# A change to a kernel

A Trainium2 kernel in raw Bass. Each change is traced through the code before it is run; then its result is given, and at the end why.

## The inputs

From the reference program:

~~~python
kernel_name = 'mk_conv_attn_hybrid_d2_conv_nhwc128_r2_5cfb89'
~~~

The reference program's inputs, by name, type and shape:

~~~text
x: float32 [2, 32, 32, 64]
L0_conv_norm1_g: float32 [64]
L0_conv_norm1_b: float32 [64]
L0_conv_qkv_w: float32 [64, 192]
L0_conv_qkv_b: float32 [192]
L0_conv_rpb: float32 [4, 13, 13]
L0_conv_proj_w: float32 [64, 64]
L0_conv_proj_b: float32 [64]
L0_conv_norm2_g: float32 [64]
L0_conv_norm2_b: float32 [64]
L0_conv_fc1_w: float32 [64, 256]
L0_conv_fc1_b: float32 [256]
L0_conv_fc2_w: float32 [256, 64]
L0_conv_fc2_b: float32 [64]
L1_attn_Wq: float32 [64, 512]
L1_attn_Wk: float32 [64, 512]
L1_attn_Wv: float32 [64, 512]
L1_attn_Wu: float32 [512, 64]
L1_attn_bu: float32 [64]
L1_ffn_ffn_w1: float32 [33, 19, 64, 256]
L1_ffn_ffn_b1: float32 [33, 19, 256]
L1_ffn_ffn_w2: float32 [33, 19, 256, 64]
L1_ffn_ffn_b2: float32 [33, 19, 64]
L1_ffn_wq: float32 [33, 19, 64, 64]
L1_ffn_wk: float32 [33, 19, 64, 64]
L1_ffn_wv: float32 [33, 19, 64, 64]
L1_ffn_wo: float32 [33, 19, 64, 64]
L1_ffn_attn_mask: bool [33, 19]
L1_ffn_ffn_mask: bool [33, 19]
~~~

## The kernel

This version passes the check below. Parts that the changes do not touch are left out, as marked.

~~~python
from contextlib import ExitStack
import numpy as np
import concourse.bass as bass
from concourse import mybir
F32 = mybir.dt.float32
F16 = mybir.dt.float16
I32 = mybir.dt.int32
U8 = mybir.dt.uint8
ALU = mybir.AluOpType
ACT = mybir.ActivationFunctionType
AX = mybir.AxisListType
P = 128
B, HH, WW, C = 2, 32, 32, 64
TOK = HH * WW
NT = TOK // P
BLK = 512
NB = TOK // BLK
EPS = 1e-5
NEG = -1e30
NH0, WIN = 4, 7
# ... lines 21 to 24 left out
NTILE = B * NT
UN0 = NTILE * NH0
NH1 = 8
NPAIR = NH1 // 2
QT = BLK // P
NG = B * NPAIR * NB
UNITS = NG * NT
# ... lines 32 to 35 left out
LN = 6
# ... lines 37 to 44 left out
def key_chunks(t):
    first, rows, kind = window_keys(t)
    at, n = first * WW, rows * WW
    out = []
    while n > 0:
# ... lines 50 to 52 left out
        at, n = at + k, n - k
    return out
VTILES = [(WW + P * j, min(P, TOK - WW - P * j)) for j in range(NT)] + [(0, P), (P, 3 * WW)]
LAG_SUM, LAG_DRAIN, LAG_PROJ, LAG_WEIGH = 6, 7, 8, 9
# ... lines 57 to 60 left out
AHEAD, LAG_VAL = 11, 2
Y_PHASE, PIECE_PHASE, SHIFT_PHASE = 2, 4, 6
def build(nc, a, out):
    ctx = ExitStack()
    with ctx:
        def sb(name, shape, dt=F32):
            return ctx.enter_context(nc.sbuf_tensor(name, shape, dt))
        def sem(name):
            return ctx.enter_context(nc.semaphore(name))
        PS = ctx.enter_context(nc.psum_tensor("PS", [P, 8, 512], F32))
# ... lines 71 to 88 left out
        fb1 = sb("fb1", [P, 2])
# ... lines 90 to 95 left out
        mix = sb("mix", [P, NPAIR, 2, C])
        wqk = sb("wqk", [P, 2, NH1, 2, C], F16)
        xall = sb("xall", [P, B * NT, C])
# ... lines 99 to 113 left out
        most = sb("most", [P, 2, QT, 2, 2])
# ... lines 115 to 161 left out
        G0 = [part_of_PT(2, TOK), prob[:, 0:2, :]]
        xT = part_of_PT(B, TOK)[0:C + 1]
        V0 = part_of_PT(B, NT + 2, NH0, 32)
        wT = part_of_PT(3, NPAIR, 2, C)
# ... lines 166 to 176 left out
        consts_made = sem("consts_made")
# ... lines 178 to 187 left out
        def core(name):
            return {k: sem(f"{name}_{k}") for k in
                    ("scored", "biased", "maxed", "exped", "inverted", "scaled", "lo_turned", "hi_turned",
                     "lo_drained", "hi_drained", "out_summed", "out_drained", "y_filled", "y_drained")}
        c0 = core("nat")
        side_filled = sem("side_filled")
        side_drained = {"act": sem("side_drained_by_scalar"), "dve": sem("side_drained_by_vector")}
# ... lines 195 to 198 left out
        biased = sem("nat_residual_biased")
        summed = sem("nat_heads_summed")
        attended = sem("nat_residual_made")
        c1 = {k: sem(f"glob_{k}") for k in
              ("tried", "tried_max", "scored", "exped", "out_summed", "out_drained", "y_filled", "y_drained")}
        most_joined = sem("glob_most_joined")
# ... lines 205 to 210 stand in the diff
        piece_filled = sem("glob_piece_filled")
        piece_high = sem("glob_piece_high_made")
        piece_drained = sem("glob_piece_drained")
        weighed = sem("glob_weighed")
# ... lines 215 to 242 left out
        def plan(img, what, banks, who):
            for n, bank in enumerate(banks):
                SIDE.append(((what, img, n), bank, who[n]))
        for img in range(B):
            plan(img, "x", ((0, 1), (2, 3))[img], ("act", "dve"))
            plan(img, "q", (2, 3), ("dve", "dve"))
            plan(img, "k", ((0, 1), (2, 3))[img], ("dve", "dve"))
            plan(img, "v", (2, 3), ("dve", "dve"))
        plan(0, "wT", (2, 3, 2), ("dve",) * 3)
# ... lines 252 to 259 stand in the diff
        split = [key for key, _, _ in SIDE if key[0] in "qka"]
        def side_bank(key):
            return PS[:, SIDE[order[key]][1], :]
        def side_wait(e, key):
            n = order[key]
            who = SIDE[n][2]
# ... lines 266 to 277 stand in the diff
            nf = e.alloc_register("fed")
            nu = e.alloc_register("updates")
            for r in (na, nf, nu):
                e.reg_mov(r, 0)
# ... lines 282 to 322 left out
                r = start - i + WIN - 1
                part = slice(WW * di, WW * (di + 1))
                emit(di, copy(tabs[kind][part, :, start - first:start - first + WIN, :], toff[:, :, r:r + WIN, :], *args))
        def group(g):
# ... lines 327 to 333 stand in the diff
            return PS[:, 6 + (g + 1) % 2, :]
# ... lines 335 to 342 stand in the diff
            bu, bg = base(n), base(ngroups)
            def score(u):
                g, lane, qt = u // GRP, u % 2, (u % GRP) // 2
# ... lines 346 to 348 left out
                for part in range(2):
                    for j in range(NB):
                        mm = pe.matmul(scores2[u % 2][:, j * BLK:(j + 1) * BLK], qS[:, part, lane, q0:q0 + P],
                                       kS[:, lane, j * BLK:(j + 1) * BLK], start=(part == 0), stop=(part == 1))
                mm.then_inc(s["scored"], 1)
            def turn(u):
                pe.wait_ge(s["scaled"], bu + (u + 1))
                for half, bank, filled, drained in ((0, LO, "lo_turned", "lo_drained"),
# ... lines 357 to 363 left out
                    tr.then_inc(s[filled], 1)
# ... lines 365 to 393 left out
        def _(pe):
            def fill(key, mms):
                n = order[key]
                before = [m for m in range(n) if SIDE[m][1] == SIDE[n][1]]
                if before:
                    side_wait(pe, SIDE[before[-1]][0])
                mms(side_bank(key)).then_inc(side_filled, 1)
            def turn_norm(what, img, k, twice=False, blocks=range(NB)):
                pe.wait_ge(normed, k)
                for blk in blocks:
                    def tr(bank):
                        for j in range(QT):
                            t = blk * QT + j
                            n, src = (P, V[:, img * NT + t, :]) if twice else (C, xn[:, (k - 1) % 2, t, :])
                            m = pe.transpose(bank[0:n, j * P:(j + 1) * P], src, ident[:, :])
                        return m
                    fill((what, img, blk), tr)
            def queries_keys(what, img):
                w = wqk0[:, "qk".index(what)].rearrange("c h l d -> c (h l d)")
                for blk in range(NB):
                    if what == "q":
                        side_wait(pe, ("x", img, blk))
                    fill((what, img, blk), lambda bank: pe.matmul(
                        bank, w, xT[:, img, blk * BLK:(blk + 1) * BLK],
                        start=True, stop=True))
            def value_tiles(img):
                for n, tiles in enumerate((range(NT), range(NT, NT + 2))):
                    def go(bank):
                        for m, j in enumerate(tiles):
                            t0, k = VTILES[j]
                            mm = pe.matmul(bank[0:k, m * C:(m + 1) * C], xT[:, img, t0:t0 + k], wqkv[:, 2, :],
# ... lines 425 to 434 stand in the diff
                def go(bank):
                    for t in tiles:
                        for half in range(2):
                            mm = pe.matmul(bank[:, t * C:(t + 1) * C], G0[img][:, half, t * P:(t + 1) * P],
                                           fc2[:, half, :], start=(half == 0), stop=(half == 1))
# ... lines 440 to 445 stand in the diff
                    go(side_bank(("mlp", img, 0)))
            def turn_weights(n):
                def go(bank):
                    for pair in range(NPAIR):
                        m = pe.transpose(bank[:, pair * P:(pair + 1) * P],
                                         w1[:, n, 2 * pair:2 * pair + 2, :].rearrange("p h c -> p (h c)"), ident[:, :])
                    return m
                fill(("wT", 0, n), go)
            def mix_weights(lane):
                rows = slice(C * lane, C * lane + C)
                for n in range(2):
                    side_wait(pe, ("wT", 0, n))
                def go(bank):
                    for pair in range(NPAIR):
                        m = pe.matmul(bank[:, pair * C:(pair + 1) * C],
                                      wT[rows, 0, pair].rearrange("p a c -> p (a c)"), wT[rows, 1, pair, 0, :],
                                      start=True, stop=True)
                    return m
                fill(("mix", 0, lane), go)
            def fold_values():
                side_wait(pe, ("wT", 0, 2))
                def go(bank):
                    for pair in range(NPAIR):
                        for lane in range(2):
                            rows = slice(C * lane, C * lane + C)
                            m = pe.matmul(bank[rows, pair * C:(pair + 1) * C], wT[rows, 2, pair, 0, :],
                                          wu0[rows, pair, :], start=True, stop=True)
                    return m
                fill(("wu", 0, 0), go)
# ... lines 475 to 496 left out
            def nat_score(u):
                T, h = u // NH0, u % NH0
                img, t = T // NT, T % NT
                first, rows, kind = window_keys(t)
                if u >= 2:
                    pe.wait_ge(c0["biased"], u - 1)
                if u == UN0 // B:
                    side_wait(pe, ("k", 1, 0))
                    side_wait(pe, ("k", 1, 1))
                keep_busy(PS[:, u % 2, :])
                hr = slice(32 * h, 32 * h + 32)
                for part in range(2):
                    mm = pe.matmul(PS[:, u % 2, 0:rows * WW], q0S[hr, img, part, t * P:(t + 1) * P],
                                   k0S[hr, img, first * WW:(first + rows) * WW],
                                   start=(part == 0), stop=(part == 1))
                mm.then_inc(c0["scored"], 1)
            def nat_turn(u):
                pe.wait_ge(c0["exped"], u + 1)
                half = ("lo", "hi")[u % 2]
                bank = (LO, HI)[u % 2]
                if u >= 2:
                    pe.wait_ge(c0[half + "_drained"], u // 2)
                keep_busy(bank)
                for n, (_, k, _) in enumerate(key_chunks(u // NH0 % NT)):
                    tr = pe.transpose(bank[:, n * P:(n + 1) * P], prob[:, u % 3, n * P:(n + 1) * P], ident[:, :])
                tr.then_inc(c0[half + "_turned"], 1)
            def nat_values(T):
                for half in ("lo", "hi"):
                    pe.wait_ge(c0[half + "_drained"], NH0 // 2 * (T + 1))
                if T == NT:
                    side_wait(pe, ("v", 1, 1))
                if T >= 1:
                    pe.wait_ge(c0["out_drained"], T)
                chunks = key_chunks(T % NT)
                for n, (_, k, slot) in enumerate(chunks):
                    for h in range(NH0):
                        mm = pe.matmul(OB[32 * h:32 * h + 32, 0:P], V0[0:k, T // NT, slot, h, :],
                                       PT0[0:k, (T * NH0 + h) % (2 * NH0), n, :],
                                       start=(n == 0), stop=(n == len(chunks) - 1))
                mm.then_inc(c0["out_summed"], 1)
            def nat_project(T):
                if T:
                    pe.wait_ge(c0["y_drained"], T)
                pe.wait_ge(c0["out_drained"], T + 1)
                pe.matmul(YB[:, 0:NH0 * C + NH0], OT0[:, T % 2, :], pw0[:, :], start=True, stop=True)\
                  .then_inc(c0["y_filled"], 1)
            def project(n, bank):
                g, lane = PIECES[n]
                _, pair, blk, _ = group(g)
                for part in range(2):
# ... lines 547 to 600 stand in the diff
                qt, half = u // 2, u % 2
                if a:
                    pe.wait_ge(c1["tried_max"], a)
                if u == 0:
                    pe.wait_ge(piece_drained, 2 * (g + 1))
                q0 = toks.start + qt * P
                k0 = img * TOK + half * BLK
                for lane, keys in enumerate((aS, aH)):
                    rows = slice(C * lane, C * lane + C)
                    mm = pe.matmul(PS[:, 2 + lane, :], qS[rows, 0, lane, q0:q0 + P], keys[rows, k0:k0 + BLK],
                                   start=True, stop=True)
                mm.then_inc(c1["tried"], 1)
            def scores(t):
                g, kt = divmod(t, NT)
                img, _, _, toks = group(g)
                if kt == 0:
# ... lines 617 to 624 stand in the diff
                        mm = pe.matmul(PS[:, score_banks(t) + lane, :], aS[:, k0:k0 + P], qS[:, part, lane, toks],
                                       start=(part == 0), stop=(part == 1))
                mm.then_inc(c1["scored"], 1)
            def glob_values(v):
                g, kt = divmod(v, NT)
                img = group(g)[0]
# ... lines 631 to 640 stand in the diff
                    if g == (ROW_T + 3) // NT:
                        pe.wait_ge(control_ready, 1)
                    if g >= 2:
                        pe.wait_ge(c1["y_drained"], 2 * (g - 1))
                for lane in range(2):
                    cols = slice(C * lane, C * lane + C)
                    mm = pe.matmul(PS[cols, 6 + g % 2, :], V[:, img * NT + kt, cols], PT[:, g % 2, lane, kt, :],
                                   start=(kt == 0), stop=(kt == NT - 1))
                if kt == NT - 1:
                    mm.then_inc(c1["out_summed"], 1)
            def head_outputs(g, half):
                pair = group(g)[1]
                if half == 0:
                    pe.wait_ge(c1["out_drained"], g + 1)
                else:
                    pe.wait_ge(c1["y_drained"], 2 * g + 1)
# ... lines 657 to 661 left out
                mm.then_inc(c1["y_filled"], 1)
            def turn_shift(g):
                pe.wait_ge(shift_made, g + 1)
                pe.wait_ge(piece_drained, min(2 * (g + 3), 2 * NG))
                if g >= 2:
                    pe.wait_ge(c1["y_drained"], 2 * (g - 1))
# ... lines 668 to 673 left out
            def turn_state(blk, bank):
                which = ("lo", "hi")[blk % 2]
                for j in range(QT):
                    m = pe.transpose(bank[0:C, j * P:(j + 1) * P], xn[:, blk // NB, (blk % NB) * QT + j, :], ident[:, :])
# ... lines 678 to 683 stand in the diff
                    scores(t)
                if 0 <= t + AHEAD < UNITS:
                    try_scores(t + AHEAD)
                if 0 <= t - LAG_VAL < UNITS:
                    glob_values(t - LAG_VAL)
# ... lines 689 to 720 stand in the diff
                if t == STATE_T:
                    pe.wait_ge(normed, 3 * B + 1)
                    pe.wait_ge(shift_drained, 2 * (STATE_T // NT + 2))
                    turn_state(0, small_bank(STATE_T // NT))
# ... lines 725 to 727 left out
                if t == ROW_T:
                    pe.wait_ge(shift_drained, 2 * (ROW_T // NT + 2))
# ... lines 730 to 814 left out
        def act_attention(act, s, base, ngroups):
            n = GRP * ngroups
            bu, bg = base(n), base(ngroups)
            for i in range(n + LAG_YD):
                if i < n:
# ... lines 820 to 822 left out
                    act.activation(prob[:, i % 3, :], scores2[i % 2], ACT.Exp, bias=negm[:, i % 4:i % 4 + 1],
                                   scale=1.0, accum_out=rsum[:, i % 4:i % 4 + 1]).then_inc(s["exped"], 1)
# ... lines 825 to 835 left out
        def _(act):
# ... lines 837 to 851 left out
            def drain(key, out, func, **kw):
                act.wait_ge(side_filled, order[key] + 1)
                n = out.shape[0]
                ins = act.activation(out, side_bank(key)[0:n, :], func, **kw)
                ins.then_inc(*((side_high, 1) if key in split else (side_drained["act"], 1)))
            def drain_x(img, what, col):
                dst = xT[0:C, img, :] if what == "x" else yT[img]
                drain((what, img, 0), dst[:, 0:BLK], ACT.Identity, scale=norm[:, col:col + 1],
                      bias=norm[:, col + 1:col + 2])
# ... lines 861 to 866 left out
            def drain_h(img, blk):
                for half in range(2):
                    drain(("h", img, 2 * blk + half), G0[img][:, half, blk * BLK:(blk + 1) * BLK], ACT.Gelu,
                          bias=fb1[:, half:half + 1], scale=1.0)
            def drain_a(img, blocks=range(NB)):
                for blk in blocks:
                    key = ("a", img, blk)
# ... lines 874 to 891 left out
            def high_part(piece, bank, scales=(None, 1.0 / C), made=piece_high):
                what, lane, blk = piece
                if what == "v":
                    half = QT // 2
                    ins = act.activation(V[:, blk * QT:blk * QT + half, :],
                                         bank[:, 0:half * P].rearrange("p (t c) -> p t c", t=half), ACT.Copy)
                else:
                    dst = kS[:, lane] if what == "k" else qS[:, 0, lane]
                    ins = act.activation(dst[:, blk * BLK:(blk + 1) * BLK], bank, ACT.Copy,
                                         scale=scales["kq".index(what)])
                ins.then_inc(made, 1)
            def high_query(n, bank):
                g, lane = PIECES[n]
                act.wait_ge(piece_filled, n + 1)
                act.activation(qS[:, 0, lane, group(g)[3]], bank, ACT.Copy, scale=1.0 / C).then_inc(piece_high, 1)
# ... lines 907 to 912 left out
            for i in range(UN0 + LAG_DRAIN - NH0 + 1):
                if i < UN0:
# ... lines 915 to 919 left out
                    act.activation(prob[:, i % 3, 0:w], sbias[:, i % 3, 0:w], ACT.Exp,
                                   bias=negm[:, i % 4:i % 4 + 1], scale=-1.0).then_inc(c0["exped"], 1)
                u = i - 2
                if 0 <= u < UN0 and u % 2 == 0:
                    act.wait_ge(c0["lo_turned"], u // 2 + 1)
                    nat_drain(act.activation, ACT.Copy, LO, u).then_inc(c0["lo_drained"], 1)
                if i >= LAG_DRAIN and (i - LAG_DRAIN) % NH0 == 0:
                    T = (i - LAG_DRAIN) // NH0
                    act.wait_ge(c0["out_summed"], T + 1)
                    act.activation(OT0[:, T % 2, :], OB[:, 0:P], ACT.Copy).then_inc(c0["out_drained"], 1)
                if i == at_step["x", 1][1]:
                    drain_x(1, "x", 0)
# ... lines 932 to 939 left out
                if i == at_step["wu", 0][1]:
                    drain_values()
                if i == at_step["y", 0][1]:
                    drain_x(0, "y", 2)
                if i == at_step["h", 0][1]:
                    drain_h(0, 0)
                if i == at_step["H", 0][1]:
# ... lines 947 to 955 stand in the diff
            for t in STEPS:
                g, phase = divmod(t, NT)
                if 0 <= t < UNITS:
                    act.wait_ge(c1["scored"], t + 1)
                    b0 = score_banks(t)
                    act.activation(PT[:, g % 2, :, phase, :], PS[:, b0:b0 + 2, :], ACT.Exp).then_inc(c1["exped"], 1)
                if 1 <= g <= NG and phase == 1:
                    act.wait_ge(c1["out_summed"], g)
# ... lines 964 to 984 stand in the diff
                    drain_a(1, (1,))
                if t == STATE_T:
                    drain_state(0, small_bank(STATE_T // NT))
# ... lines 988 to 995 left out
            def attend(na, step, slot):
# ... lines 997 to 999 left out
                twice = ws[:, :, :].rearrange("c n (o d) -> c n o d", o=1).to_broadcast([C, 3, 2, C])
                for rows in (slice(0, C), slice(C, P)):
                    act.activation(wsS[rows, 0], twice, ACT.Copy).then_inc(routed_high, 1)
# ... lines 1003 to 1006 left out
                act.wait_ge(c2["y_drained"], base(N2["y"]) + N2["y"])
            def feed(nf, step, slot):
# ... lines 1009 to 1019 left out
                for two, bank in enumerate((LO, HI)):
                    act.wait_ge(ffn_out_filled, act.snap(nf * 2) + (two + 1))
                    act.activation(aT[:, 2 * two * BLK:(2 * two + 1) * BLK], bank[0:C, :], ACT.Identity,
                                   bias=b2s[0:C, 0:1], scale=1.0).then_inc(rf["lo_drained"], 1)
            scan(act, attend, feed, None)
        @block.gpsimd
        def _(pool):
# ... lines 1027 to 1079 left out
            def split_weights():
                side_wait(pool, ("mix", 0, 1))
                twice = mix[:, :, :, :].rearrange("p n l (o c) -> p (n l) o c", o=1).to_broadcast([P, NH1, 2, C])
# ... lines 1083 to 1131 left out
        def _(dve):
# ... lines 1133 to 1136 left out
            def moment(k, x, n):
# ... lines 1138 to 1153 left out
            def moments(k, x):
                for n in range(LN):
                    moment(k, x, n)
# ... lines 1157 to 1167 left out
            def filled(key):
                dve.wait_ge(side_filled, order[key] + 1)
                return side_bank(key)
            def tiles_of(img):
                return slice(img * NT, (img + 1) * NT)
            def drain_x(img, what, col):
                bank = filled((what, img, 1))
                dst = xT[0:C, img, :] if what == "x" else yT[img]
                dve.tensor_scalar(dst[:, BLK:TOK], bank[0:C, :], norm[:, col:col + 1], norm[:, col + 1:col + 2],
                                  ALU.mult, ALU.add).then_inc(side_drained["dve"], 1)
# ... lines 1178 to 1199 left out
            def low_part(piece, bank, scales=(None, 1.0 / C), done=piece_drained):
                what, lane, blk = piece
                toks = slice(blk * BLK, (blk + 1) * BLK)
                if what == "v":
                    half = QT // 2
# ... lines 1205 to 1213 left out
            def weigh_heads(T):
# ... lines 1215 to 1219 left out
                dve.tensor_tensor(yh[:, T % YH], YB[:, 0:NH0 * C].rearrange("p (h c) -> p h c", h=NH0),
                                  rinv0[:, T % 2, :].rearrange("p (h o) -> p h o", o=1).to_broadcast([P, NH0, C]),
                                  ALU.mult).then_inc(c0["y_drained"], 1)
            def add_mlp(img):
# ... lines 1224 to 1226 left out
                dve.tensor_tensor(x1, xb[:, tiles_of(img), :], bank.rearrange("p (t c) -> p t c", t=NT), ALU.add)\
                   .then_inc(side_drained["dve"], 1)
                side_wait(dve, ("mlp", img, 0))
                dve.tensor_tensor(x2[:, tiles_of(img), :], x1, rows(bu1[:, :]), ALU.add).then_inc(biased, 1)
            def drain_a(img, blocks=range(NB)):
                for blk in blocks:
                    toks = slice(img * TOK + blk * BLK, img * TOK + (blk + 1) * BLK)
                    dve.tensor_tensor(aS[C:P, toks], split_bank(("a", img, blk))[C:P, :], aH[C:P, toks], ALU.subtract)\
                       .then_inc(side_drained["dve"], 1)
            def centre_weights(n):
                bank = filled(("wT", 0, n)).rearrange("p (m c) -> p m c", c=C)
                dve.tensor_copy(wT0[:, n, :], bank[:, :, 0]).then_inc(weights_first, 1)
                dve.wait_ge(weights_first, n + 1)
                dve.tensor_tensor(wT[:, n].rearrange("p n a c -> p (n a) c"), bank, bc(wT0[:, n, :], 2 * NPAIR), ALU.subtract)\
                   .then_inc(side_drained["dve"], 1)
            def low_query(n, bank):
                g, lane = PIECES[n]
                toks = group(g)[3]
# ... lines 1245 to 1250 stand in the diff
            dve.wait_ge(bias_expanded, 1)
            dve.wait_ge(consts_made, 2)
            n = NH0 * REL
            for bank in range(4):
                j0, k = 9 * bank, min(9, WW - 9 * bank)
                last = dve.tensor_tensor(tall[:, :, j0:j0 + k].rearrange("p n j -> p j n"),
                                         PS[0:WW, 4 + bank, 0:k * n].rearrange("p (j n) -> p j n", n=n),
# ... lines 1258 to 1261 left out
            drain_x(0, "x", 0)
# ... lines 1263 to 1266 left out
            dve.tensor_reduce(low_rows[:, :], second, AX.XY, ALU.add, negate=True).then_inc(low_rows_made, 1)
# ... lines 1268 to 1270 left out
            dve.wait_ge(consts_made, 3)
# ... lines 1272 to 1276 left out
            for i in range(UN0 + LAG_WEIGH - NH0 + 1):
                if i == (NT - 1) * NH0:
                    dve.wait_ge(last_table_made, ROWS)
                if i < UN0:
                    _, nrows, kind = window_keys(i // NH0 % NT)
# ... lines 1282 to 1285 left out
                    dve.tensor_tensor_reduce(sbias[:, i % 3, 0:w], PS[:, i % 2, 0:w],
                                             tabs[kind][:, i % NH0, :, :].rearrange("p a b -> p (a b)"),
                                             1.0, -3 * NEG, ALU.add, ALU.min, negm[:, i % 4:i % 4 + 1])\
                       .then_inc(c0["biased"], 1)
                u = i - 2
                if 0 <= u < UN0 and u % 2 == 1:
                    dve.wait_ge(c0["hi_turned"], u // 2 + 1)
                    nat_drain(dve.tensor_copy, None, HI, u).then_inc(c0["hi_drained"], 1)
# ... lines 1294 to 1299 left out
                if i == at_step["x", 1][1]:
                    drain_x(1, "x", 0)
                if i == at_step["q", 1][1]:
                    drain_q(1)
                if i == at_step["k", 1][1]:
                    drain_k(1)
                if i == at_step["v", 1][1]:
                    drain_v(1)
                if i == at_step["wT", 0][1]:
                    centre_weights(0)
                    centre_weights(1)
                if i == at_step["wk", 0][1]:
# ... lines 1312 to 1319 stand in the diff
                    drain_x(0, "y", 2)
                if i == at_step["mlp", 0][1]:
                    add_mlp(0)
                if 0 < i - at_step["mlp", 0][1] <= LN // 2:
                    for n in range(2):
                        moment(4, xall[:, tiles_of(0), :], 2 * (i - at_step["mlp", 0][1] - 1) + n)
                if i == LN3_STEP:
# ... lines 1327 to 1340 stand in the diff
                                  most[:, g % 2, :, 1, :], ALU.min).then_inc(most_joined, 1)
                dve.wait_ge(most_joined, g + 1)
                dve.tensor_scalar(shift16[:, g % 2], most2[:, g % 2], 1.0 / KEYC, None, ALU.mult).then_inc(shift_made, 1)
            def weigh_outputs(g, half):
                dve.wait_ge(c1["y_filled"], 2 * g + half + 1)
                qts = slice(2 * half, 2 * half + 2)
# ... lines 1347 to 1349 left out
                dve.wait_ge(weighed, 4 * g + half + 1)
                dve.tensor_tensor(yw[:, qts], y[:, :, :, 0:C],
                                  w.rearrange("p t (l o) -> p t l o", o=1).to_broadcast([P, 2, 2, C]), ALU.mult)\
                   .then_inc(c1["y_drained"], 1)
            def add_outputs(g):
                img, _, blk, _ = group(g)
                part = x2[:, blk * QT:(blk + 1) * QT, :]
                dve.wait_ge(biased, 2 + img)
                dve.wait_ge(c1["y_drained"], 2 * g + 2)
                dve.tensor_tensor(part, part, yw[:, :, 0, :], ALU.add).then_inc(weighed, 1)
                dve.wait_ge(weighed, 4 * g + 3)
                dve.tensor_tensor(part, part, yw[:, :, 1, :], ALU.add).then_inc(weighed, 1)
# ... lines 1362 to 1416 left out
            def drain_state(img, bank):
                dve.wait_ge(r3["hi_filled"], img + 1)
                dve.tensor_copy(aT[:, img * TOK + BLK:(img + 1) * TOK], bank[0:C, :]).then_inc(r3["hi_drained"], 1)
            for t in STEPS:
                g, phase = divmod(t, NT)
# ... lines 1422 to 1432 stand in the diff
                    drain_a(1, (0,))
                if t == INPUT_T + 2:
                    drain_a(1, (1,))
# ... lines 1436 to 1440 left out
                if 0 <= t + AHEAD < UNITS:
                    greatest(t + AHEAD)
                if phase == PIECE_PHASE and 0 <= g + 1 < NG:
                    join_greatest(g + 1)
                if 1 <= g <= NG and phase == PIECE_PHASE + 1:
# ... lines 1446 to 1459 stand in the diff
                    key_table(t - KEY_T)
                if t == STATE_MOMENT_T:
                    dve.wait_ge(weighed, 4 * NG // B)
                if 0 <= t - STATE_MOMENT_T < LN:
                    moment(3 * B + 1, x2[:, tiles_of(0), :], t - STATE_MOMENT_T)
                if t == STATE_DIVIDE_T:
                    divide(3 * B + 1)
            dve.wait_ge(weighed, 4 * NG)
# ... lines 1468 to 1476 left out
            def attend(na, step, slot):
# ... lines 1478 to 1480 left out
                twice = ws[:, :, :].rearrange("c n (o d) -> c n o d", o=1).to_broadcast([C, 3, 2, C])
# ... lines 1482 to 1517 left out
        def _(sp):
# ... lines 1519 to 1590 left out
~~~

## The check

Each version is built for the chip and then run in the instruction-level simulator with its race detector on. The run must end, and the outputs must be finite and agree with the reference within bounds. A version can fail by a data race, a semaphore race, a deadlock, NaN or inf, wrong values, a read of memory that it has not written, or a refusal by the build. The simulator fills memory that was never written with NaN and refuses most reads of bytes that still belong to an earlier tile. The race detector takes semaphore waits and drains, with what follows from them, as order. Queue order serves between TensorE's matmuls and transposes, except in the row-tile case below; on another engine it does not order a compute instruction's write after an earlier compute instruction's read, whatever the distance. It also counts as data races, when nothing orders them, two engines on one PSUM bank and 32-partition quadrant, reads included; two matmuls from different row tiles of one tiling mode into one bank and quadrant; and two Pool instructions in which different Q7 cores both read or both write the same 16 partitions, the cores being counted from each operand's start partition. A wait on an engine's compute instruction covers its earlier compute instructions. Most reads of SBUF or PSUM bytes last written under another tensor's name are refused, padding included.

## Change 1, to the kernel above

~~~diff
--- before.py
+++ after.py
@@ -205,6 +205,7 @@
         shift_made = sem("glob_shift_made")
         shift_filled = sem("glob_shift_filled")
         shift_drained = sem("glob_shift_drained")
+        gelu_made = sem("glob_gelu_made")
         weights_loaded = sem("glob_weights_loaded")
         weights_split = sem("glob_weights_split")
         weights_first = sem("glob_weights_first")
@@ -252,8 +253,8 @@
         plan(0, "mix", (3, 2), ("act",) * 2)
         plan(0, "wu", (3,), ("act",))
         for img in range(B):
-            plan(img, "y", ((2, 3), (6, 7))[img], ("act", "dve"))
-            plan(img, "h", ((2, 3, 2, 3), (0, 1, 4, 5))[img], ("act",) * 4)
+            plan(img, "y", ((2, 3), (7, 7))[img], ("act", "dve"))
+            plan(img, "h", ((2, 3, 2, 3), (7, 6, 6, 6))[img], ("act", ("act", "dve")[img], "act", "act"))
             plan(img, "mlp", ((3,), (7,))[img], ("dve",))
             plan(img, "a", ((2, 3), (7, 7))[img], ("dve", "dve"))
         order = {key: n for n, (key, _, _) in enumerate(SIDE)}
@@ -266,12 +267,13 @@
             e.wait_ge(side_drained[who], sum(w == who for _, _, w in SIDE[:n + 1]))
         at_step = {("x", 1): (9, 10), ("q", 1): (12, 13), ("k", 1): (15, 16), ("v", 1): (19, 20),
                    ("wT", 0): (24, 25), ("wk", 0): (27, 28), ("mix", 0): (30, 31), ("wu", 0): (33, 34),
-                   ("y", 0): (47, 48), ("h", 0): (49, 50), ("H", 0): (51, 52), ("mlp", 0): (53, 57),
-                   ("a", 0): (63, 64)}
-        PIECE_STEPS = (65, 66)
+                   ("y", 0): (45, 46), ("h", 0): (47, 48), ("H", 0): (49, 50), ("mlp", 0): (51, 53),
+                   ("a", 0): (59, 60)}
+        PIECE_STEPS = ((61, 62), (65, 66), (67, 68))
+        TRY_STEP, STEP0 = 63, -5
         LN1_STEP = 1
         SUM_STEP = 39
-        LN2_STEP, LN3_STEP = SUM_STEP + LN + 1, at_step["mlp", 0][1] + LN // 2 + 2
+        LN2_STEP, LN3_STEP = SUM_STEP + LN // 2 + 2, at_step["mlp", 0][1] + LN // 2 + 2
         def scan(e, attend, feed, after, ahead=None):
             word = e.alloc_register("word")
             na = e.alloc_register("attended")
@@ -327,7 +329,7 @@
             img, pair, b = g // (NPAIR * NB), g // NB % NPAIR, g % NB
             return img, pair, img * NB + b, slice(g % 4 * BLK, (g % 4 + 1) * BLK)
         PIECES = [(g, lane) for g in range(NG) for lane in range(2)]
-        STEPS = range(-AHEAD, UNITS + 6)
+        STEPS = range(STEP0, UNITS + 6)
         def score_banks(t):
             return (0, 4)[t % 2]
         def small_bank(g):
@@ -335,8 +337,8 @@
         ROUTED = [(what, lane, b) for what in ("k", "q") for lane in range(2) for b in range(NB)]
         ROUTED += [("v", None, b) for b in range(NB)]
         N_SPLIT, N_FSPLIT = 4 + len(ROUTED), 2 + B * NB
-        MOMENT_T, DIVIDE_T, TURN_T, HIDDEN_T = -10, -8, -7, -6
-        MLP_T, MOMENT2_T, DIVIDE2_T, INPUT_T, KEY_T = 7, 9, 14, 23, 27
+        MOMENT_T, DIVIDE_T, TURN_T, HIDDEN_T, GELU_T = -2, 5, 7, (9, 15, 16, 17), 18
+        MLP_T, MOMENT2_T, DIVIDE2_T, INPUT_T, KEY_T = 23, 26, 33, 39, 45
         STATE_MOMENT_T, STATE_DIVIDE_T, STATE_T, ROW_T = 70, 77, 79, 87
         def pe_attention(pe, s, base, ngroups, y_of):
             n = GRP * ngroups
@@ -425,10 +427,11 @@
                                            start=True, stop=True)
                         return mm
                     fill(("v", img, n), go)
-            def hidden(img, blk):
-                side_wait(pe, ("y", img, blk))
-                for half in range(2):
-                    fill(("h", img, 2 * blk + half), lambda bank: pe.matmul(
+            def hidden(img, parts):
+                for n in parts:
+                    blk, half = n // 2, n % 2
+                    side_wait(pe, ("y", img, blk))
+                    fill(("h", img, n), lambda bank: pe.matmul(
                         bank, fc1[:, half * P:(half + 1) * P], yT[img][:, blk * BLK:(blk + 1) * BLK],
                         start=True, stop=True))
             def mlp(img, tiles):
@@ -440,6 +443,8 @@
                     return mm
                 if tiles[0] == 0:
                     side_wait(pe, ("h", img, 3))
+                    if img:
+                        pe.wait_ge(gelu_made, 1)
                 if tiles[-1] == NT - 1:
                     go(side_bank(("mlp", img, 0))).then_inc(side_filled, 1)
                 else:
@@ -547,54 +552,6 @@
                     m = pe.matmul(bank, wqk[:, part, pair * 2 + lane, :, :].rearrange("p a c -> p (a c)"),
                                   aS[:, blk * BLK:(blk + 1) * BLK], start=(part == 0), stop=(part == 1))
                 m.then_inc(piece_filled, 1)
-            pe.wait_ge(consts_made, 3)
-            nat_score(0)
-            nat_score(1)
-            for i in range(UN0 + LAG_PROJ - NH0 + 1):
-                if i + 2 < UN0:
-                    nat_score(i + 2)
-                if 1 <= i <= UN0:
-                    nat_turn(i - 1)
-                if i >= LAG_SUM and (i - LAG_SUM) % NH0 == 0 and (i - LAG_SUM) // NH0 < NTILE:
-                    nat_values((i - LAG_SUM) // NH0)
-                if i >= LAG_PROJ and (i - LAG_PROJ) % NH0 == 0:
-                    nat_project((i - LAG_PROJ) // NH0)
-                if i == at_step["x", 1][0]:
-                    turn_norm("x", 1, 2)
-                if i == at_step["q", 1][0]:
-                    queries_keys("q", 1)
-                if i == at_step["k", 1][0]:
-                    queries_keys("k", 1)
-                if i == at_step["v", 1][0]:
-                    value_tiles(1)
-                if i == at_step["wT", 0][0]:
-                    pe.wait_ge(weights_loaded, 16 * 8)
-                    turn_weights(0)
-                    turn_weights(1)
-                if i == at_step["wk", 0][0]:
-                    turn_weights(2)
-                    mix_weights(0)
-                if i == at_step["mix", 0][0]:
-                    mix_weights(1)
-                if i == at_step["wu", 0][0]:
-                    fold_values()
-                if i == at_step["y", 0][0]:
-                    turn_norm("y", 0, 3)
-                if i == at_step["h", 0][0]:
-                    hidden(0, 0)
-                if i == at_step["H", 0][0]:
-                    hidden(0, 1)
-                if 0 <= i - at_step["mlp", 0][0] < NT // 2:
-                    mlp(0, range(2 * (i - at_step["mlp", 0][0]), 2 * (i - at_step["mlp", 0][0]) + 2))
-                if i == at_step["a", 0][0]:
-                    turn_norm("a", 0, 4, twice=True)
-                if i == PIECE_STEPS[0]:
-                    pe.wait_ge(weights_split, 1)
-                    pe.wait_ge(c0["biased"], UN0)
-                    side_wait(pe, ("a", 0, 0))
-                    side_wait(pe, ("a", 0, 1))
-                    for n in range(2):
-                        project(n, PS[:, n, :])
             def try_scores(a):
                 g, u = divmod(a, NT)
                 img, _, _, toks = group(g)
@@ -617,8 +574,6 @@
                     pe.wait_ge(shift_drained, 2 * (g + 1))
                 if t >= 2:
                     pe.wait_ge(c1["exped"], t - 1)
-                if t == 0:
-                    side_wait(pe, ("h", 1, 3))
                 k0 = img * TOK + kt * P
                 for part in range(2):
                     for lane in range(2):
@@ -631,10 +586,9 @@
                 pe.wait_ge(c1["exped"], v + 1)
                 if kt == 0:
                     pe.wait_ge(piece_drained, min(2 * (g + 3), 2 * NG))
-                    if g == 1:
-                        side_wait(pe, ("mlp", 1, 0))
-                    if g == 3:
-                        side_wait(pe, ("a", 1, 1))
+                    for key, at in ((("h", 1, 0), 1), (("h", 1, 3), 2), (("mlp", 1, 0), 3), (("a", 1, 1), 5)):
+                        if g == at:
+                            side_wait(pe, key)
                     if g == (STATE_T + 3) // NT:
                         pe.wait_ge(r3["lo_drained"], 1)
                         pe.wait_ge(r3["hi_drained"], 1)
@@ -678,6 +632,60 @@
                 m.then_inc(r3[which + "_filled"], 1)
             def show_row(bank=YB):
                 pe.transpose(bank[0:1, 0:C], aT[:, 0:1], ident[0:C, 0:C]).then_inc(row_turned, 1)
+            pe.wait_ge(consts_made, 3)
+            nat_score(0)
+            nat_score(1)
+            for i in range(UN0 + LAG_PROJ - NH0 + 1):
+                if i + 2 < UN0:
+                    nat_score(i + 2)
+                if 1 <= i <= UN0:
+                    nat_turn(i - 1)
+                if i >= LAG_SUM and (i - LAG_SUM) % NH0 == 0 and (i - LAG_SUM) // NH0 < NTILE:
+                    nat_values((i - LAG_SUM) // NH0)
+                if i >= LAG_PROJ and (i - LAG_PROJ) % NH0 == 0:
+                    nat_project((i - LAG_PROJ) // NH0)
+                if i == at_step["x", 1][0]:
+                    turn_norm("x", 1, 2)
+                if i == at_step["q", 1][0]:
+                    queries_keys("q", 1)
+                if i == at_step["k", 1][0]:
+                    queries_keys("k", 1)
+                if i == at_step["v", 1][0]:
+                    value_tiles(1)
+                if i == at_step["wT", 0][0]:
+                    pe.wait_ge(weights_loaded, 16 * 8)
+                    turn_weights(0)
+                    turn_weights(1)
+                if i == at_step["wk", 0][0]:
+                    turn_weights(2)
+                    mix_weights(0)
+                if i == at_step["mix", 0][0]:
+                    mix_weights(1)
+                if i == at_step["wu", 0][0]:
+                    fold_values()
+                if i == at_step["y", 0][0]:
+                    turn_norm("y", 0, 3)
+                if i == at_step["h", 0][0]:
+                    hidden(0, (0, 1))
+                if i == at_step["H", 0][0]:
+                    hidden(0, (2, 3))
+                if 0 <= i - at_step["mlp", 0][0] < 2:
+                    mlp(0, range(4 * (i - at_step["mlp", 0][0]), 4 * (i - at_step["mlp", 0][0]) + 4))
+                if i == at_step["a", 0][0]:
+                    turn_norm("a", 0, 4, twice=True)
+                for x, (at, _) in enumerate(PIECE_STEPS):
+                    if i == at:
+                        if x == 0:
+                            pe.wait_ge(weights_split, 1)
+                            side_wait(pe, ("a", 0, 0))
+                            side_wait(pe, ("a", 0, 1))
+                        else:
+                            pe.wait_ge(c0["biased"], UN0)
+                            pe.wait_ge(piece_drained, 2 * x)
+                        for lane in range(2):
+                            project(2 * x + lane, PS[:, (2, 0, 0)[x] + lane, :])
+                if TRY_STEP <= i:
+                    try_scores(i - TRY_STEP)
             for t in STEPS:
                 g, phase = divmod(t, NT)
                 if 0 <= t < UNITS:
@@ -689,32 +697,27 @@
                 if 1 <= g <= NG and phase in (Y_PHASE, Y_PHASE + 1):
                     head_outputs(g - 1, phase - Y_PHASE)
                 n = 2 * (g + 3) + phase - PIECE_PHASE
-                if phase in (PIECE_PHASE, PIECE_PHASE + 1) and 4 <= n < 2 * NG:
+                if phase in (PIECE_PHASE, PIECE_PHASE + 1) and 6 <= n < 2 * NG:
                     pe.wait_ge(piece_drained, n)
                     if g >= 1:
                         pe.wait_ge(c1["y_drained"], 2 * g)
-                    if g == -1:
-                        side_wait(pe, ("y", 1, 1))
                     project(n, small_bank(g))
                 if phase == SHIFT_PHASE and 0 <= g + 1 < NG:
+                    if g < 0:
+                        pe.wait_ge(c0["out_drained"], NTILE)
+                        pe.wait_ge(c0["y_drained"], NTILE)
                     turn_shift(g + 1)
-                if t == -AHEAD + 2:
-                    for n in (2, 3):
-                        pe.wait_ge(piece_drained, n)
-                        project(n, PS[:, n - 2, :])
+                if t in (TURN_T, HIDDEN_T[1], MLP_T, INPUT_T):
+                    pe.wait_ge(shift_drained, 2 * (t // NT + 2))
                 if t == TURN_T:
-                    pe.wait_ge(c0["out_drained"], NTILE)
-                    pe.wait_ge(c0["y_drained"], NTILE)
-                    turn_norm("y", 1, 5)
-                if t == HIDDEN_T:
-                    pe.wait_ge(piece_drained, 4)
-                    hidden(1, 0)
-                    hidden(1, 1)
+                    turn_norm("y", 1, 5, blocks=(0,))
+                if t == TURN_T + 1:
+                    turn_norm("y", 1, 5, blocks=(1,))
+                if t in HIDDEN_T:
+                    hidden(1, (HIDDEN_T.index(t),))
                 if t == MLP_T:
-                    pe.wait_ge(shift_drained, 2 * (MLP_T // NT + 2))
                     mlp(1, range(NT))
                 if t == INPUT_T:
-                    pe.wait_ge(shift_drained, 2 * (INPUT_T // NT + 2))
                     turn_norm("a", 1, 6, twice=True, blocks=(0,))
                 if t == INPUT_T + 1:
                     turn_norm("a", 1, 6, twice=True, blocks=(1,))
@@ -947,9 +950,10 @@
                     drain_h(0, 1)
                 if i == at_step["a", 0][1]:
                     drain_a(0)
-                if i == PIECE_STEPS[1]:
-                    for n in range(2):
-                        high_query(n, PS[:, n, :])
+                for x, (_, at) in enumerate(PIECE_STEPS):
+                    if i == at:
+                        for lane in range(2):
+                            high_query(2 * x + lane, PS[:, (2, 0, 0)[x] + lane, :])
             def drain_state(img, bank):
                 act.wait_ge(r3["lo_filled"], img + 1)
                 act.activation(aT[:, img * TOK:img * TOK + BLK], bank[0:C, :], ACT.Copy).then_inc(r3["lo_drained"], 1)
@@ -964,21 +968,23 @@
                     act.activation(OT[:, (g - 1) % 2, :], PS[:, 6 + (g - 1) % 2, :], ACT.Copy)\
                        .then_inc(c1["out_drained"], 1)
                 n = 2 * (g + 3) + phase - PIECE_PHASE
-                if phase in (PIECE_PHASE, PIECE_PHASE + 1) and 4 <= n < 2 * NG:
+                if phase in (PIECE_PHASE, PIECE_PHASE + 1) and 6 <= n < 2 * NG:
                     high_query(n, small_bank(g))
                 if phase == SHIFT_PHASE and 0 <= g + 1 < NG:
                     act.wait_ge(shift_filled, g + 2)
                     for lane in range(2):
                         act.activation(qS[0:1, 0, lane, group(g + 1)[3]], small_bank(g)[C * lane:C * lane + 1, :],
                                        ACT.Copy).then_inc(shift_drained, 1)
-                if t == -AHEAD + 2:
-                    for n in (2, 3):
-                        high_query(n, PS[:, n - 2, :])
                 if t == TURN_T:
                     drain_x(1, "y", 2)
-                if t == HIDDEN_T:
-                    drain_h(1, 0)
-                    drain_h(1, 1)
+                if t in HIDDEN_T and t != HIDDEN_T[1]:
+                    n = HIDDEN_T.index(t)
+                    drain(("h", 1, n), G0[1][:, n % 2, n // 2 * BLK:(n // 2 + 1) * BLK], ACT.Identity,
+                          bias=fb1[:, n % 2:n % 2 + 1], scale=1.0)
+                if t == GELU_T:
+                    side_wait(act, ("h", 1, 1))
+                    side_wait(act, ("h", 1, 3))
+                    act.activation(G0[1], G0[1], ACT.Gelu).then_inc(gelu_made, 1)
                 if t == INPUT_T:
                     drain_a(1, (0,))
                 if t == INPUT_T + 1:
@@ -1245,6 +1251,11 @@
                 dve.wait_ge(piece_high, n + 1)
                 dve.scalar_tensor_tensor(qS[:, 1, lane, toks], bank, 1.0 / C, qS[:, 0, lane, toks],
                                          ALU.mult, ALU.subtract).then_inc(piece_drained, 1)
+            def greatest(a):
+                g, u = divmod(a, NT)
+                dve.wait_ge(c1["tried"], a + 1)
+                dve.tensor_reduce(most[:, g % 2, u // 2, u % 2, :], PS[:, 2:4, :], AX.X, ALU.max, negate=True)\
+                   .then_inc(c1["tried_max"], 1)
             dve.wait_ge(x_loaded[0], 16)
             moments(1, xall[:, tiles_of(0), :])
             divide(1)
@@ -1312,8 +1323,9 @@
                     centre_weights(2)
                 if i == SUM_STEP:
                     dve.wait_ge(attended, NT)
-                if 0 < i - SUM_STEP <= LN:
-                    moment(3, xall[:, tiles_of(0), :], i - SUM_STEP - 1)
+                if 0 < i - SUM_STEP <= LN // 2:
+                    for n in range(2):
+                        moment(3, xall[:, tiles_of(0), :], 2 * (i - SUM_STEP - 1) + n)
                 if i == LN2_STEP:
                     divide(3)
                 if i == at_step["y", 0][1]:
@@ -1327,14 +1339,12 @@
                     divide(4, twice=True)
                 if i == at_step["a", 0][1]:
                     drain_a(0)
-                if i == PIECE_STEPS[1]:
-                    for n in range(2):
-                        low_query(n, PS[:, n, :])
-            def greatest(a):
-                g, u = divmod(a, NT)
-                dve.wait_ge(c1["tried"], a + 1)
-                dve.tensor_reduce(most[:, g % 2, u // 2, u % 2, :], PS[:, 2:4, :], AX.X, ALU.max, negate=True)\
-                   .then_inc(c1["tried_max"], 1)
+                for x, (_, at) in enumerate(PIECE_STEPS):
+                    if i == at:
+                        for lane in range(2):
+                            low_query(2 * x + lane, PS[:, (2, 0, 0)[x] + lane, :])
+                if TRY_STEP <= i:
+                    greatest(i - TRY_STEP)
             def join_greatest(g):
                 dve.wait_ge(c1["tried_max"], NT * (g + 1))
                 dve.tensor_tensor(most2[:, g % 2].rearrange("p l q -> p q l"), most[:, g % 2, :, 0, :],
@@ -1422,11 +1432,13 @@
                 if 1 <= g <= NG and phase in (Y_PHASE + 1, Y_PHASE + 2):
                     weigh_outputs(g - 1, phase - Y_PHASE - 1)
                 n = 2 * (g + 3) + phase - PIECE_PHASE - 1
-                if phase in (PIECE_PHASE + 1, PIECE_PHASE + 2) and 4 <= n < 2 * NG:
+                if phase in (PIECE_PHASE + 1, PIECE_PHASE + 2) and 6 <= n < 2 * NG:
                     low_query(n, small_bank(g))
-                if t == -AHEAD + 3:
-                    for n in (2, 3):
-                        low_query(n, PS[:, n - 2, :])
+                if t == TURN_T + 2:
+                    drain_x(1, "y", 2)
+                if t == HIDDEN_T[1] + 1:
+                    dve.tensor_scalar(G0[1][:, 1, 0:BLK], filled(("h", 1, 1)), fb1[:, 1:2], None, ALU.add)\
+                       .then_inc(side_drained["dve"], 1)
                 if t == MLP_T + 1:
                     add_mlp(1)
                 if t == INPUT_T + 1:
@@ -1446,14 +1458,12 @@
                     add_outputs(g - 1)
                 if t == MOMENT_T:
                     dve.wait_ge(attended, NTILE)
-                    moments(5, xall[:, tiles_of(1), :])
+                if 0 <= t - MOMENT_T < LN:
+                    moment(5, xall[:, tiles_of(1), :], t - MOMENT_T)
                 if t == DIVIDE_T:
                     divide(5)
-                if t == TURN_T:
-                    drain_x(1, "y", 2)
-                if 0 <= t - MOMENT2_T < LN // 2:
-                    for n in range(2):
-                        moment(6, xall[:, tiles_of(1), :], 2 * (t - MOMENT2_T) + n)
+                if 0 <= t - MOMENT2_T < LN:
+                    moment(6, xall[:, tiles_of(1), :], t - MOMENT2_T)
                 if t == DIVIDE2_T:
                     divide(6, twice=True)
                 if 0 <= t - KEY_T < 7:
~~~

### Trace

1. The diff, hunk by hunk.
 - A semaphore `gelu_made` is added.
 - `plan` moves image 1's "y" to bank 7 twice and "h" to banks 7, 6, 6, 6, with "h" 1 drained by dve.
 - `at_step` entries move earlier. `PIECE_STEPS` becomes three pairs, and `TRY_STEP, STEP0 = 63, -5` is new. `LN2_STEP` changes.
 - `STEPS` starts at -5 instead of -11. `MOMENT_T` through `KEY_T` move.
 - `hidden` takes a list of parts, and `mlp` waits on `gelu_made`.
 - The PE natural loop moves below the helper definitions. It gains three piece rounds (banks 2-3, 0-1, 0-1) and `try_scores(i - TRY_STEP)`.
 - `scores` loses its wait on ("h", 1, 3). `glob_values` gains side waits at g = 1, 2, 3, 5.
 - The PE step loop moves projections, y, h, mlp and a.
 - ScalarE gets the piece rounds, Identity drains for "h" of image 1, and one in-place Gelu over `G0[1]`.
 - VectorE gets `greatest` earlier in the text, piece rounds, `greatest(i - TRY_STEP)` in its natural loop, the y drain, one "h" drain, and respread moments.

2. Step constants. `NT` = 1024/128 = 8, `NTILE` = 16, `UN0` = 64, `NG` = 2*4*2 = 16 and `UNITS` = 128. In the three-part pieces, n = 2x + lane gives 0..5. In the step loop n = 2(g+3) + phase - 4. At g = -1 and phase 4 or 5, n = 4 or 5, which the bound `6 <= n` now excludes. At g = 0, n = 6 or 7. Every piece is produced once on PE, ScalarE and VectorE.

3. Does the first piece collide with the "a" transposes in banks 2 and 3? PE does `side_wait(pe, ("a", 0, 0))` and the same for block 1 before `project(lane, PS[:, 2 + lane, :])`. Both "a" drains are therefore complete. Pieces 2 and 3 go to banks 0 and 1 behind `c0["biased"], UN0`, which covers the last natural read of those banks, and behind `piece_drained, 2`. Pieces 4 and 5 wait for `piece_drained, 4`. These closings hold.

4. Does the first try overwrite piece 0? `try_scores(0)` at i = 63 has u = 0 and waits `piece_drained, 2*(0+1)` = 2. Both reads of banks 2 and 3 are finished by then. Operand `qS` of group 0 is written by that time as well.

5. First main-loop scores. `scores(0)` writes banks 0 and 1, whose last users are pieces 4 and 5. `try_scores(8)`, with g = 1, waits `piece_drained, 4`, and `try_scores(16)`, at t = 5, waits for 6. `scores` at kt == 0 has no wait of its own for pieces 4 and 5. The printed `project(n, ...)` for n = 6 comes later. The printed wait in `scores` is `shift_drained, 2*(g+1)`, and `turn_shift(0)` at t = -2 waits `piece_drained, min(2*3, 32)` = 6. PE passes that before t = 0, so banks 0 and 1 are free.

6. Image 1's "h" path. ("h", 1, 0) at t = 9 uses bank 7, and parts 1 to 3 at t = 15, 16, 17 use bank 6. Each `fill` waits for the preceding user of its bank in `SIDE`. `glob_values(8)`, which starts group 1 in bank 7, runs at t = 10 and waits ("h", 1, 0). Group 2 in bank 6 starts at v = 16, at t = 18, and waits ("h", 1, 3). The drains of ("h", 1, 0..3) are ScalarE, VectorE, ScalarE, ScalarE. The in-place Gelu waits both ("h", 1, 1) and ("h", 1, 3), which covers both engines' writes. The mlp at t = 23 waits `gelu_made, 1`. The `ACT.Gelu` form reads and writes SBUF, which is legal.

7. Image 1's "y" transposes go to bank 7 at t = 7 and 8. At t = 7, g = 0, so the added wait is `shift_drained, 4`. The shift for group 1 used `small_bank(0)` = bank 7, and it is drained by then. The second block's `fill` waits for ScalarE's drain of block 0. VectorE drains it at t = 9. That closes too.

8. Trip counts of the tries, engine by engine. PE's natural loop is `range(UN0 + LAG_PROJ - NH0 + 1)` = `range(64 + 8 - 4 + 1)` = 0..68. With `if TRY_STEP <= i: try_scores(i - TRY_STEP)` it issues tries 0..5. The PE step loop begins at t = -5, so `try_scores(t + AHEAD)` begins with try 6. Each try 0..127 is issued once.

9. VectorE's natural loop is `range(UN0 + LAG_WEIGH - NH0 + 1)` = `range(64 + 9 - 4 + 1)` = 0..69. With `if TRY_STEP <= i: greatest(i - TRY_STEP)` it issues greatest 0..6. The step loop at t = -5 then issues `greatest(-5 + 11)` = `greatest(6)` again. The printed guards hold no upper bound that removes the extra trip.

10. Does the extra `greatest(6)` at i = 69 deadlock? It waits `c1["tried"], 7`. PE issues try 6 at t = -5 after `tried_max >= 6`, which greatest 0..5 at i = 63..68 supply. At t = -5 phase is 3, so no printed wait there needs later VectorE work. The wait is met and `tried_max` becomes 7.

11. Is the repeat harmless? PE at t = -4 reaches `try_scores(7)`, which waits only `tried_max, 7` because u = 7 is not 0. The first `greatest(6)` satisfies that. PE then writes `PS[:, 2, :]` and `PS[:, 3, :]`. The repeat on VectorE waits `tried, 7`, already met by try 6, and reads `PS[:, 2:4, :]`. Nothing orders the repeat's read against try 7's write. PE's wait covers instructions up to the first `greatest(6)`, and the repeat comes after it. The Trainium skill's PSUM page says a TensorE write and a VectorE read on one bank and quadrant at once raise a collision.

12. Does the surplus heal? After the repeat, `tried_max` is 8 before `greatest(7)` has run. `try_scores(8)` waits for 8, so it too is free to overwrite banks 2 and 3 before `greatest(7)` reads them; its `piece_drained, 4` wait was met earlier. Every later try is one release ahead: try a+1 needs a+1 counts, and those exist after `greatest(a-1)`. The hazard recurs through the remaining tries, apart from waits that happen to order some of them.

13. Weighing. The piece banks, the Gelu and the side banks close on printed waits. The seventh `greatest` of VectorE's natural loop does not close. It blocks nothing, and it leaves a PSUM read of banks 2 and 3 unordered with PE's next write. Altered maxima might change values as well, but the detector meets the unordered pair first. The forecast is a data race at try 7 against the repeated `greatest(6)`.

Verdict before the run: it fails with a data race (chance of passing: 4 in 100).

### Result

The version deadlocked.

~~~text
DeadlockException: Deadlock detected!
simulate(): machine quiescent with 30 timeline(s) still parked — deadlock:
  core 0 I-1178: parked on SemWait { wait: SyncWait { sync_type: semaphore, id: 144, ant_name: Some("glob_tried_max"), wait_mode: sem_ge_imm, wait_value: Some(6), wait_reg: None }, receive_overhead_ns: 29 }
  core 0 I-4155: parked on SemWait { wait: SyncWait { sync_type: semaphore, id: 153, ant_name: Some("glob_shift_filled"), wait_mode: sem_ge_imm, wait_value: Some(1), wait_reg: None }, receive_overhead_ns: 8 }
[cut]
~~~

## Trying a fix

I-1178 waits for `glob_tried_max` 6, which fits PE's `try_scores(6)` at t = -5; I-4155 waits for `glob_shift_filled` 1, ScalarE's at t = -2. The message is cut there. ScalarE's natural loop is range(64 + 7 - 4 + 1), so i ends at 67, while the new `PIECE_STEPS` sets the third drains at 68. `high_query(4)` and `high_query(5)` are never issued. VectorE at i = 68 parks in `low_query(4)` on `piece_high` 5, before `greatest(5)`; `tried_max` stays at 5. A repair can put that round inside all three loops: (66, 67) does so without lengthening one. The same mismatch of trip counts gives VectorE the second `greatest(6)` of step 9; its guard needs an end at TRY_STEP + AHEAD + STEP0 = 69.

~~~diff
--- before.py
+++ after.py
@@ -270,5 +270,5 @@
                    ("y", 0): (45, 46), ("h", 0): (47, 48), ("H", 0): (49, 50), ("mlp", 0): (51, 53),
                    ("a", 0): (59, 60)}
-        PIECE_STEPS = ((61, 62), (65, 66), (67, 68))
+        PIECE_STEPS = ((61, 62), (65, 66), (66, 67))
         TRY_STEP, STEP0 = 63, -5
         LN1_STEP = 1
@@ -1344,5 +1344,5 @@
                         for lane in range(2):
                             low_query(2 * x + lane, PS[:, (2, 0, 0)[x] + lane, :])
-                if TRY_STEP <= i:
+                if TRY_STEP <= i < TRY_STEP + AHEAD + STEP0:
                     greatest(i - TRY_STEP)
             def join_greatest(g):
~~~

ScalarE now reaches pieces 4 and 5 at i = 67, after its last `out_drained`. PE at i = 66 waits for `piece_drained` 4, which VectorE supplies at its own i = 66 without needing later PE work, so no cycle forms. VectorE issues greatest 0 to 5 there and 6 onward in the step loop, one per try. The risk left is a fault the deadlock hid, such as image 1's later `yT` meeting storage declared in left-out lines. Chance of passing: 72 in 100.

The patched version passed the check.

The run confirms that both edits together pass the check; the patched version was not run on a chip. The patch cures the deadlock. No run tested the new bound on `greatest` alone, so the repeat's race stays a finding from the code. PE now fills pieces 4 and 5 at i = 66, the step in which VectorE drains pieces 2 and 3. One more trip of ScalarE's loop would also have reached step 68.

## Why change 1 failed

A wait can be met only if the engine that owes the increments reaches the step that issues them. Here the rule comes from the code: ScalarE acts on a piece round where `i == at`, inside a loop whose length follows from `LAG_DRAIN`, while PE's and VectorE's follow from `LAG_PROJ` and `LAG_WEIGH`. Before the change the one round was `PIECE_STEPS = (65, 66)`, inside all three loops. A chip would hang too, since no instruction supplies the missing increments; the Trainium skill's "Debugging Trainium Hangs" lists unsatisfiable semaphore waits as a cause.

The trace in hindsight. Step 2 went wrong: "Every piece is produced once on PE, ScalarE and VectorE." It counted the values of n but never checked that each engine's loop reaches the step. Steps 8 and 9 worked out PE's and VectorE's ranges; no step worked out ScalarE's.

Step 10 is false as a result: it says "greatest 0..5 at i = 63..68 supply" the six counts, but `greatest(5)` is never reached. Step 5's "PE passes that before t = 0" is false too, since `piece_drained` never reaches 6 and PE stops at t = -5. Step 13 repeats the error: "The piece banks, the Gelu and the side banks close on printed waits" fails for pieces 4 and 5, and its forecast of a data race was wrong.

The duplicate `greatest(6)` of steps 9 to 12 does stand in the failing code, but VectorE parks one trip earlier, so its race was never reached. The patched version does not have it: its bound stops VectorE's natural loop after `greatest(5)`.

To carry over. When a change schedules work at a fixed step inside loops of several engines, compute every engine's own last trip and check that its half of the handshake falls within it, before studying races further on.
